# A change to a kernel

A Trainium2 kernel in raw Bass. Each change is traced through the code before it is run; then its result is given, and at the end why.

## The inputs

From the reference program:

~~~python
kernel_name = 'mk_gnn_preln_d4_gnn_r8_08e29d'
~~~

The reference program's inputs, by name, type and shape:

~~~text
x: float32 [12500, 16]
src: int32 [412500]
dst: int32 [412500]
edge_attr_16: float32 [412500, 16]
edge_type_8: int32 [412500]
edge_type_90: int32 [412500]
L0_gnn_W1: float32 [16, 96]
L0_gnn_a_src1: float32 [3, 32]
L0_gnn_a_dst1: float32 [3, 32]
L0_gnn_b1: float32 [96]
L0_gnn_W2: float32 [96, 32]
L0_gnn_a_src2: float32 [1, 32]
L0_gnn_a_dst2: float32 [1, 32]
L0_gnn_b2: float32 [32]
L0_gnn_Wf: float32 [32, 16]
L0_gnn_bf: float32 [16]
L1_gnn_W1: float32 [8, 16, 16]
L1_gnn_root1: float32 [16, 16]
L1_gnn_b1: float32 [16]
L1_gnn_W2: float32 [8, 16, 16]
L1_gnn_root2: float32 [16, 16]
L1_gnn_b2: float32 [16]
L2_gnn_W1: float32 [64, 32]
L2_gnn_b1: float32 [64]
L2_gnn_W2: float32 [16, 64]
L2_gnn_b2: float32 [16]
L3_gnn_Ws: float32 [16, 16]
L3_gnn_Wa: float32 [1, 48]
L3_gnn_weight: float32 [30, 16, 16]
L3_gnn_w_comp: float32 [90, 30]
~~~

## The kernel

This version passes the check below. Parts that the changes do not touch are left out, as marked.

~~~python
from contextlib import ExitStack
import numpy as np
import concourse.bass as bass
from concourse import mybir
F32 = mybir.dt.float32
BF16 = mybir.dt.bfloat16
F16 = mybir.dt.float16
I16 = mybir.dt.int16
I32 = mybir.dt.int32
ALU = mybir.AluOpType
ACT = mybir.ActivationFunctionType
AX = mybir.AxisListType
P = 128
N, FD = 12500, 16
# ... lines 15 to 17 left out
J = 52
EP = 2 * J * -(-E // (P * 2 * J))
NCH = EP // J
# ... lines 21 to 29 left out
NPE = 16
JP = J - NPE
# ... lines 32 to 39 left out
class Stage:
    def __init__(self, nc, name):
        self.nc, self.name, self.stack, self.sems = nc, name, ExitStack(), []
        self.credits = []
    def __enter__(self):
        return self
    def sb(self, name, shape, dt=F32):
        return self.stack.enter_context(self.nc.sbuf_tensor(f"{self.name}_{name}", shape, dt))
    def ps(self, name, shape):
        return self.stack.enter_context(self.nc.psum_tensor(f"{self.name}_{name}", shape, F32))
    def sem(self, name, credit=0):
        s = self.nc.alloc_semaphore(f"{self.name}_{name}")
        self.sems.append(s)
        if credit:
            self.credits.append((s, credit))
        return s
    def grant(self, eng):
        for s, credit in self.credits:
            eng.sem_inc(s, credit)
# ... lines 59 to 63 left out
class Order:
    def __init__(self, eng, sem, base=0):
        self.eng, self.sem, self.base, self.n = eng, sem, base, 0
# ... lines 67 to 156 left out
def split_ids(nc, g, a):
    with Stage(nc, "split") as s:
# ... lines 159 to 164 left out
        with nc.Block() as block:
# ... lines 166 to 177 left out
            def _(dve):
# ... lines 179 to 181 left out
                dve.sem_inc(word_ready, 1)
# ... lines 183 to 192 left out
def gather_by_node(nc, g, name, table, index, width, consume, per_turn):
    with Stage(nc, name) as s:
# ... lines 195 to 199 left out
        with nc.Block() as block:
            @block.gpsimd
            def _(pool):
                with pool.Fori(0, NG // 2) as i:
                    for k in range(2):
                        pool.wait_ge(staged[k], i + 1)
                        pool.sem_inc(g.gate, 1)
# ... lines 207 to 210 left out
            def _(dve):
                with dve.Fori(0, NG // 2) as i:
# ... lines 213 to 224 left out
def node_ranges(nc, g):
    n_rows = P * CSPLIT
    dst_rows = g.dst_d.rearrange("p (k c) -> (p k) c", k=CSPLIT)
    with Stage(nc, "ranges") as r:
        cnt, row_f, row_i = r.sb("cnt", [P, NT]), r.sb("rowf", [P, NT]), r.sb("rowi", [P, NT], I32)
        node_g, cnt_g, seen = r.sb("node", [P, GT]), r.sb("cntg", [P, GT]), r.sb("seen", [P, n_rows])
        with Stage(nc, "heads") as s:
# ... lines 232 to 234 left out
            with nc.Block() as block:
# ... lines 236 to 247 left out
                def _(dve):
# ... lines 249 to 251 left out
                    with dve.Fori(0, NG) as i:
# ... lines 253 to 268 left out
        with Stage(nc, "limits") as s:
# ... lines 270 to 278 left out
            with nc.Block() as block:
# ... lines 280 to 295 left out
                def _(pool):
                    pool.wait_ge(asked, 1)
                    pool.wait_ge(stored, 32)
                    pool.sem_inc(g.gate, 1)
# ... lines 300 to 337 left out
def project(nc, g, name, x, width, weights, cols, table=None, keep=None, put=None, dt=F32):
    if cols <= 512:
        T, per_bank = GT, 512 // cols
        pieces = [(c, c // per_bank, c % per_bank * cols, 0, cols) for c in range(T)]
    else:
        T, most = 1, -(-cols // -(-cols // 512))
        pieces = [(0, n, 0, c, min(most, cols - c)) for n, c in enumerate(range(0, cols, most))]
# ... lines 345 to 349 left out
    with Stage(nc, name) as s:
        rows_in = [s.sb(f"x{k}", [P, T, width]) for k in range(2)]
        turned = [s.sb(f"xt{k}", [width, T * P], dt) for k in range(2)]
        rows_out = [s.sb(f"y{k}", [P, T, cols]) for k in range(2)]
# ... lines 354 to 363 left out
            first = s.sb("first", [P, node_table.shape[1]])
# ... lines 365 to 368 left out
        with nc.Block() as block:
            @block.vector
            def _(dve):
# ... lines 372 to 374 left out
                def turn(i, first=False, last=False):
                    o = Order(dve, dve_o, i * 2)
                    for k in range(2):
# ... lines 378 to 384 left out
                        for n in range(banks):
# ... lines 386 to 389 left out
                            else:
                                t0, m = part[0][0], len(part)
                                ins = dve.tensor_copy(
                                    rows_out[k][:, t0:t0 + m, :],
                                    y_ps[k][n][:, 0:m * cols].rearrange("p (t c) -> p t c", t=m))
# ... lines 395 to 408 left out
                with dve.Fori(1, turns - 1) as i:
# ... lines 410 to 415 left out
            def _(pe):
# ... lines 417 to 433 left out
                with pe.Fori(0, turns - 1) as i:
# ... lines 435 to 437 left out
            def _(act):
                with act.Fori(0, turns) as i:
# ... lines 440 to 447 left out
            def _(sp):
                s.grant(sp)
                with sp.Fori(0, turns) as i:
                    for k in range(2):
                        sp.wait_ge(copied[k], i + 2)
                        if table is None:
                            sp.sem_inc(stored[k], 16)
# ... lines 455 to 464 left out
            def _(pool):
                if expand is None:
                    return
                with pool.Fori(0, turns) as i:
                    for k in range(2):
                        pool.wait_ge(to_put_ready[k], i + 1)
                        pool.sem_inc(g.gate, 1)
                        for t in range(T):
                            pool.indirect_dma_start(expand, rows(row_g[k][:, t:t + 1]), to_put[k][:, t, :], None)\
                                .then_inc(out[k], 16)
                for k in range(2):
                    pool.wait_ge(stored[k], 16 * turns + 16)
                    pool.wait_ge(out[k], 16 * T * turns)
                if put_kept and node_table is not table:
                    pool.wait_ge(by_node_out, 16)
                pool.sem_inc(g.gate, 1)
                pool.indirect_dma_start(first[:, :], None, node_table, rows(g.dst_first[:, :])).then_inc(got, 16)
                pool.wait_ge(ready, 1)
                pool.indirect_dma_start(expand, rows(g.first_row[:, :]), first_v[:, :], None).then_inc(put_first, 16)
                pool.wait_ge(put_first, 16)
def spread(nc, g, name, values, node_table, expand, width):
    w_t = node_table.shape[1]
    with Stage(nc, name) as s:
        vals = [s.sb(f"v{k}", [P, GT, width]) for k in range(2)]
        row_g = [s.sb(f"row{k}", [P, GT], I32) for k in range(2)]
        first = s.sb("first", [P, w_t])
        first_v = s.sb("firstv", [P, width])
        got, ready, put = s.sem("got"), s.sem("ready"), s.sem("put")
        staged = [s.sem(f"staged{k}") for k in range(2)]
        out = [s.sem(f"out{k}") for k in range(2)]
        with nc.Block() as block:
            @block.vector
            def _(dve):
                def turn(i, first):
                    for k in range(2):
                        if not first:
                            dve.wait_ge(out[k], i * (16 * GT))
                        grp = bass.ds((i * 2 + k) * GT, GT)
                        dve.tensor_copy(row_g[k][:, :], g.start_row[:, grp])
                        dve.tensor_copy(vals[k][:, :, :], values[:, grp, :]).then_inc(staged[k], 1)
                turn(0, True)
                with dve.Fori(1, NG // 2) as i:
                    turn(i, False)
                dve.wait_ge(got, 16)
                dve.tensor_copy(first_v[:, :], first[:, w_t - width:w_t]).then_inc(ready, 1)
            @block.gpsimd
            def _(pool):
                pool.indirect_dma_start(first[:, :], None, node_table, rows(g.dst_first[:, :])).then_inc(got, 16)
                with pool.Fori(0, NG // 2) as i:
                    for k in range(2):
                        pool.wait_ge(staged[k], i + 1)
                        pool.sem_inc(g.gate, 1)
                        for c in range(GT):
                            pool.indirect_dma_start(expand, rows(row_g[k][:, c:c + 1]), vals[k][:, c, :], None)\
                                .then_inc(out[k], 16)
                for k in range(2):
                    pool.wait_ge(out[k], 16 * GT * (NG // 2))
                pool.wait_ge(ready, 1)
                pool.indirect_dma_start(expand, rows(g.first_row[:, :]), first_v[:, :], None).then_inc(put, 16)
                pool.wait_ge(put, 16)
def scan_sum(dve, out, keep, values, before):
    return dve.tensor_tensor_scan(out, keep, values, before, ALU.mult, ALU.add)
# ... lines 527 to 534 stand in the diff
        self.keep = [e[0][:, :, :].rearrange("p j o -> p (j o)") for e in self.extra]
        self.sums = [s.sb(f"sums{k}", [P, J, sums_w]) for k in range(2)]
        self.index_in, self.extra_in, self.gathered, self.used, self.done, self.stored = (
            [s.sem(f"{n}{k}", c) for k in range(2)] for n, c in
            (("index_in", 0), ("extra_in", 0), ("gathered", 0), ("used", 0), ("done", 1), ("stored", 16)))
        self.stage = s
    def load(self, sp):
        self.stage.grant(sp)
        def turn(i, first):
            for k in range(2):
                if not first:
                    sp.wait_ge(self.gathered[k], i * (16 * self.cols))
                sp.dma_start(self.index[k][:, :], chunk(self.index_d, i, k)).then_inc(self.index_in[k], 16)
                sp.wait_ge(self.done[k], i + 1)
                for n, e in enumerate(self.extras):
                    sp.dma_start(self.extra[k][n][:, :, :], chunk(e, i, k)).then_inc(self.extra_in[k], 16)
        turn(0, True)
        with sp.Fori(1, NCH // 2) as i:
            turn(i, False)
    def wait_to_gather(self, pool, turn, k):
        pool.wait_ge(self.done[k], turn + 1)
        pool.wait_ge(self.index_in[k], turn * 16 + 16)
    def gather_column(self, pool, table, k, j):
        pool.indirect_dma_start(self.rows[k][:, j, :], None, table, rows(self.index[k][:, j:j + 1]))\
            .then_inc(self.gathered[k], 16)
    def gather_chunk(self, pool, g, table, turn, k):
# ... lines 561 to 569 stand in the diff
        act.wait_ge(self.done[k], i + 2)
        act.dma_start(chunk(acc, i, k), self.sums[k][:, :, :]).then_inc(self.stored[k], 16)
    def all_stored(self, act):
        for k in range(2):
            act.wait_ge(self.stored[k], 16 * (NCH // 2) + 16)
    def wait_rows(self, dve, i, k):
        dve.wait_ge(self.gathered[k], i * (16 * self.cols) + 16 * self.cols)
    def wait_extra(self, dve, i, k):
        dve.wait_ge(self.extra_in[k], (i + 1) * (16 * len(self.extras)))
class SplitTable:
    def __init__(self, s, sources, width, rest=None):
        self.sources, self.width = sources, width
        self.parts = s.sb("parts", [P, 3, NLO, width, NHI], BF16)
        n = NHI * NLO * width
        rest = s.sb("restt", [P, n])[:, :] if rest is None else rest[:, 0:n]
        self.rest = rest.rearrange("p (h k f) -> p h k f", h=NHI, k=NLO)
        self.ready = s.sem("parts_ready")
    def split(self, dve, o):
        rest = self.rest
        if NT < NLO * NHI:
            o.link(dve.memset(rest, 0.0))
        at = 0
        for t in self.sources:
            w = t.shape[2]
            o.step(dve.tensor_copy(rest.rearrange("p h k f -> p (h k) f")[:, 0:NT, at:at + w], t))
            at += w
        assert at == self.width
        dve.wait_ge(o.sem, o.base + o.n)
        for n in range(3):
            for k in range(NLO):
                part, one = self.parts[:, n, k, :, :].rearrange("p f h -> p h f"), self.rest[:, :, k, :]
                o.link(dve.tensor_copy(part, one))
                if n < 2:
                    o.step(dve.tensor_tensor(one, one, part, ALU.subtract))
            if n < 2:
                dve.wait_ge(o.sem, o.base + o.n)
        dve.sem_inc(self.ready, 1)
    def column(self, part, k):
        return self.parts[:, part, k, :, :].rearrange("p f h -> p (f h)")
class At:
    def __init__(self, turn, k):
        self.turn, self.k, self.c = turn, k, turn * 2 + k
    def next(self):
        return At(self.turn, 1) if self.k == 0 else At(self.turn + 1, 0)
    def prev(self):
        return At(self.turn, 0) if self.k == 1 else At(self.turn - 1, 1)
    def is_first(self):
        return isinstance(self.turn, int) and self.turn == 0
class Finder:
    def __init__(self, s, g, sources, width, columns, room, rest=None):
        self.g, self.width, self.columns = g, width, columns
        self.first_col, self.groups, self.halves = J - columns, columns // QC, columns // 2
        self.table = SplitTable(s, sources, width, rest)
        self.low = [s.sb(f"low{k}", [P, columns * P], F16) for k in range(2)]
        self.low_hot = [s.sb(f"lowhot{k}", [P, NLO, QC * P], BF16) for k in range(2)]
        self.high = [s.sb(f"high{k}", [P, columns]) for k in range(2)]
        self.high_hot = [s.sb(f"highhot{k}", [P, columns, NHI]) for k in range(2)]
        self.picked = s.sb("picked", [P, 2, width, NHI])
        self.found_ps = [s.ps(f"found{k}", [P, 2, room]) for k in range(2)]
        self.low_built, self.high_built, self.found, self.taken = (
            s.sem(n) for n in ("low_built", "high_built", "found", "taken"))
        self.low_in, self.high_in = ([s.sem(f"{n}{k}") for k in range(2)] for n in ("low_in", "high_in"))
        self.low_v = g.low_d.rearrange("(c m) -> c m", m=J * P)
# ... lines 633 to 641 left out
    def build_low(self, dve, a, q, fresh=False):
# ... lines 643 to 651 left out
    def spread_high(self, dve, o, a):
# ... lines 653 to 657 left out
        dve.sem_inc(self.high_built, 1)
    def take(self, dve, o, a, n, into, fresh=False):
# ... lines 660 to 664 left out
        o.link(dve.tensor_tensor(self.picked[:, :, :, :],
                                 self.found_ps[n % 2][:, :, 0:size].rearrange("p c (f h) -> p c f h", f=self.width),
                                 self.high_hot[a.k][:, 2 * n:2 * n + 2, :].unsqueeze(2)
                                 .to_broadcast([P, 2, self.width, NHI]), ALU.mult))
        j = self.first_col + 2 * n
        dve.tensor_reduce(into[a.k][:, j:j + 2, 0:self.width], self.picked[:, :, :, :], AX.X, ALU.add)\
            .then_inc(self.taken, 1)
    def fetch(self, dve, o, a, n, into, first=False, last=False):
        if n > 0:
            self.take(dve, o, a, n - 1, into, fresh=first and n == 1)
        elif not first:
            self.take(dve, o, a.prev(), self.halves - 1, into)
        if n % 2 == 0:
            q = n // 2 + 1
            if q < self.groups:
                self.build_low(dve, a, q, fresh=first and q < 2)
            elif not last:
                self.build_low(dve, a.next(), 0)
    def all_taken(self, dve, a):
        dve.wait_ge(self.taken, a.c * self.halves + self.halves)
    def find(self, pe, a, n, first=False):
        H = a.c * self.halves + n
        if n % 2 == 0:
            pe.wait_ge(self.low_built, a.c * self.groups + n // 2 + 1)
        if not (first and n < 2):
            pe.wait_ge(self.taken, H - 1)
        hot = self.low_hot[(a.k * self.groups + n // 2) % 2]
        for c in range(2):
            col = (n % 2) * 2 + c
            for part in range(3):
                for k in range(NLO):
                    last = pe.matmul(self.found_ps[n % 2][:, c, 0:self.width * NHI], hot[:, k, col * P:(col + 1) * P],
                                     self.table.column(part, k), start=part == 0 and k == 0,
                                     stop=part == 2 and k == NLO - 1)
        last.then_inc(self.found, 1)
def attention_pass(nc, g, name, heads, width, columns, sources, table, expand, sums_d, kinds=False, to_zero=()):
    by_edge_z, by_source_z = to_zero or ((), ())
    hw = heads * width
    sw = hw + 2 * heads
    W = width + heads
    JG = J - columns
    with Stage(nc, name) as s:
        rows_t = [s.sb(f"rows{k}", [P, J, table.shape[1]]) for k in range(2)]
        index = [s.sb(f"index{k}", [P, J], I32) for k in range(2)]
        keep_in = [s.sb(f"keep{k}", [P, J]) for k in range(2)]
        dst_in = [s.sb(f"dstin{k}", [P, J, heads]) for k in range(2)]
        kind_in = [s.sb(f"kind{k}", [P, J]) for k in range(2)] if kinds else None
        sums = [s.sb(f"sums{k}", [P, J, sums_d.shape[1]]) for k in range(2)]
        scaled = s.sb("scaled", [P, J, heads, width])
        hot = s.sb("hot", [P, J, R8]) if kinds else None
        dst_part = [s.sb(f"dst{k}", [P, J, heads]) for k in range(2)]
        top = [s.sb(f"top{k}", [P, J + 1, heads]) for k in range(2)]
        e_, penalty = s.sb("e", [P, J, heads]), s.sb("penalty", [P, J])
        drop, factor = s.sb("drop", [P, 2, J, heads]), s.sb("factor", [P, 2, J, heads])
        f = Finder(s, g, sources, W, columns, 256 if W * NHI <= 256 else 512)
        last_step = f.halves - 1
        misc_ps = s.ps("miscp", [P, 512])
        keep_ps, count_ps = misc_ps[:, 0:J], misc_ps[:, J:J + R8]
        decay_ps, weight_ps = (misc_ps[:, n:n + J * heads].rearrange("p (j h) -> p j h", h=heads)
                               for n in (J + R8, J + R8 + J * heads))
        dve_o, rows_used, done, dropped, raised = (s.sem(n) for n in ("dve", "rows_used", "done", "dropped", "raised"))
# ... lines 726 to 731 stand in the diff
                                        [t.shape[0] * t.shape[1] // P for t in by_source_z])])
            zero_ready, zeroed_whole, zeroed = s.sem("zero_ready"), s.sem("zeroed_whole"), s.sem("zeroed")
        with nc.Block() as block:
            @block.sync
            def _(sp):
                def turn(a, fresh=False):
                    i, k = a.turn, a.k
                    if not fresh:
                        sp.wait_ge(gathered[k], i * (16 * JG))
                    sp.dma_start(index[k][:, :], chunk(g.src_id, i, k)).then_inc(index_in[k], 16)
                    f.load(sp, a, fresh)
                    if not fresh:
                        sp.wait_ge(done, a.c - 1)
                    sp.dma_start(keep_in[k][:, :], chunk(g.keep_d, i, k)).then_inc(edges_in[k], 16)
                    sp.dma_start(dst_in[k][:, :, :], chunk(by_edge(expand), i, k)).then_inc(edges_in[k], 16)
                    if kinds:
                        sp.dma_start(kind_in[k][:, :], chunk(g.type8_d, i, k)).then_inc(edges_in[k], 16)
                for k in range(2):
                    turn(At(0, k), fresh=True)
                with sp.Fori(1, NCH // 2) as i:
                    for k in range(2):
                        turn(At(i, k))
            @block.gpsimd
            def _(pool):
                def gather(a, fresh=False):
                    if not fresh:
                        pool.wait_ge(rows_used, a.c - 1)
# ... lines 759 to 764 stand in the diff
                    gather(At(0, k), fresh=True)
                with pool.Fori(1, NCH // 2) as i:
                    for k in range(2):
                        gather(At(i, k))
            @block.vector
            def _(dve):
                o = Order(dve, dve_o)
                dve.memset(dst_part[1][:, J - 1, :], 0.0)
                dve.memset(top[1][:, J, :], 0.0)
                if to_zero:
                    dve.memset(zero[:, :], 0.0).then_inc(zero_ready, 1)
                dve.tensor_copy(count_ps, g.count_f[:, 0:R8])
                o.link(dve.memset(sums[1][:, J - 1, :], 0.0))
                f.table.split(dve, o)
                def weigh(o, a):
                    i, k = a.turn, a.k
                    dve.wait_ge(edges_in[k], i * (16 * loads) + 16 * loads)
                    o.link(dve.tensor_copy(keep_ps, keep_in[k][:, :]))
                    for h in range(heads):
                        scan_sum(dve, dst_part[k][:, :, h], keep_ps, dst_in[k][:, :, h],
                                 dst_part[1 - k][:, J - 1, h:h + 1])
                    dve.tensor_scalar(penalty[:, :], keep_in[k][:, :], -1.0, BIG, ALU.add, ALU.mult)
                    if kinds:
                        o.step(dve.tensor_tensor(hot[:, :, :], count_ps.unsqueeze(1).to_broadcast([P, J, R8]),
                                                 kind_in[k][:, :].unsqueeze(2).to_broadcast([P, J, R8]),
                                                 ALU.is_equal))
                    o.link(dve.tensor_copy(top[k][:, 0, :], top[1 - k][:, J, :]))
                    dve.wait_ge(gathered[k], i * (16 * JG) + 16 * JG)
                    f.all_taken(dve, a)
                    o.link(dve.tensor_tensor(e_[:, :, :], rows_t[k][:, :, width:W], dst_part[k][:, :, :], ALU.add))
                    o.link(dve.scalar_tensor_tensor(e_[:, :, :], e_[:, :, :], SLOPE, e_[:, :, :], ALU.mult, ALU.max))
                    for h in range(heads):
                        last = scan_max(dve, top[k][:, 1:J + 1, h], penalty[:, :], e_[:, :, h], top[k][:, 0, h:h + 1])
                    o.link(last)
                    dve.tensor_tensor(drop[:, 1, :, :], e_[:, :, :], top[k][:, 1:J + 1, :], ALU.subtract)
                    o.link(dve.tensor_tensor(drop[:, 0, :, :], top[k][:, 0:J, :], top[k][:, 1:J + 1, :],
                                             ALU.subtract))
                    dve.tensor_scalar(drop[:, 0, :, :], drop[:, 0, :, :], 0.0, None, ALU.min).then_inc(dropped, 1)
                def scale(o, a):
                    k = a.k
                    dve.wait_ge(raised, a.c + 1)
                    o.step(dve.tensor_copy(weight_ps, factor[:, 1, :, :]))
                    o.link(dve.tensor_tensor(decay_ps, factor[:, 0, :, :],
                                             keep_ps.unsqueeze(2).to_broadcast([P, J, heads]), ALU.mult))
                    for h in range(heads):
                        last = dve.tensor_tensor(scaled[:, :, h, :], rows_t[k][:, :, 0:width],
                                                 weight_ps[:, :, h].unsqueeze(2).to_broadcast([P, J, width]),
                                                 ALU.mult)
                    o.link(last)
                    dve.sem_inc(rows_used, 1)
                    if not a.is_first():
                        dve.wait_ge(stored[k], a.turn * 16)
                    o.step(dve.tensor_copy(sums[k][:, :, hw + heads:sw], top[k][:, 1:J + 1, :]))
                def add_up(o, a, step):
                    k = a.k
                    out, before = sums[k], sums[1 - k]
                    scans = hw + heads + (R8 if kinds else 0)
                    share = -(-scans // (last_step - 1))
                    for n in range((step - 2) * share, min(scans, (step - 1) * share)):
                        if n < hw:
                            c, decay, values = n, decay_ps[:, :, n // width], scaled[:, :, n // width, n % width]
                        elif n < hw + heads:
# ... lines 827 to 830 left out
                    if step == last_step:
                        o.link(last)
                        dve.sem_inc(done, 1)
                def turn(o, a, fetches=True, first=False, last=False):
                    old = a.prev()
                    for n in range(f.halves):
                        if fetches:
                            f.fetch(dve, o, a, n, rows_t, first, last)
                        elif n == 0:
# ... lines 840 to 846 left out
                        elif n == 1:
# ... lines 848 to 855 left out
                base, per = o.n, 2 * (f.halves + 12 + (1 if kinds else 0))
                with dve.Fori(1, NCH // 2 - 1) as i:
# ... lines 858 to 865 left out
            def _(pe):
# ... lines 867 to 871 left out
                with pe.Fori(1, NCH // 2) as i:
# ... lines 873 to 876 left out
            def _(act):
# ... lines 878 to 883 left out
                with act.Fori(0, NCH // 2) as i:
# ... lines 885 to 1052 left out
def finish_attention(nc, g, name, sums_d, table, bias, heads, width, into, counts=None, shared=False):
    hw = heads * width
    sw = hw + 2 * heads
    with Stage(nc, name) as s:
# ... lines 1057 to 1074 left out
        with nc.Block() as block:
            @block.sync
            def _(sp):
                with sp.Fori(0, NG // 2) as i:
# ... lines 1079 to 1083 left out
            def _(pool):
                with pool.Fori(0, NG // 2) as i:
                    for k in range(2):
                        pool.wait_ge(staged[k], i + 1)
                        pool.sem_inc(g.gate, 1)
# ... lines 1089 to 1092 left out
            def _(dve):
# ... lines 1094 to 1138 left out
                with dve.Fori(0, NG // 2 - 1) as i:
# ... lines 1140 to 1148 left out
            def _(act):
                with act.Fori(0, NG // 2) as i:
# ... lines 1151 to 1158 left out
def project_hidden(nc, g, name, mid, mid_w, w_in, b_in, hid, w_out, cols, table, kept, expand):
# ... lines 1160 to 1162 left out
    with Stage(nc, name) as s:
        turned, low, high = (s.sb(n, [mid_w if n == "turned" else hid, GT * P]) for n in ("turned", "low", "high"))
        bent = [s.sb(f"bent{k}", [hid, GT * P]) for k in range(2)]
        rows_out = [s.sb(f"y{k}", [P, GT, cols]) for k in range(2)]
        to_put = [s.sb(f"v{k}", [P, GT, vw]) for k in range(2)]
        row_g = [s.sb(f"row{k}", [P, GT], I32) for k in range(2)]
        first, first_v = s.sb("first", [P, cols]), s.sb("firstv", [P, vw])
        turned_ps = [s.ps(f"turnedp{n}", [P, C0]) for n in range(2)]
        hid_ps = [s.ps(f"hidp{n}", [P, C0]) for n in range(2)]
        y_ps = s.ps("yp", [P, GT * cols])
# ... lines 1173 to 1178 left out
        with nc.Block() as block:
            @block.tensor
            def _(pe):
                def project(G):
# ... lines 1183 to 1185 left out
                    for t in range(GT):
                        last = pe.matmul(y_ps[:, t * cols:(t + 1) * cols], bent[G % 2][:, t * P:(t + 1) * P],
# ... lines 1188 to 1218 left out
            def _(dve):
                o = Order(dve, dve_o)
                def take(G):
                    k, grp = G % 2, slice(G * GT, (G + 1) * GT)
                    dve.wait_ge(y_ready, G + 1)
                    if G > 1:
                        dve.wait_ge(stored[k], G // 2 * 16)
                        dve.wait_ge(out[k], G // 2 * (16 * GT))
                    o.link(dve.tensor_copy(rows_out[k][:, :, :], y_ps[:, :].rearrange("p (t c) -> p t c", t=GT)))
                    dve.sem_inc(y_taken, 1)
                    dve.tensor_copy(kept[:, grp, :], rows_out[k][:, :, :])
                    dve.tensor_copy(row_g[k][:, :], g.start_row[:, grp])
                    dve.tensor_copy(to_put[k][:, :, :], rows_out[k][:, :, cols - vw:]).then_inc(to_put_ready, 1)
                for G in range(NG):
                    dve.wait_ge(hid_ready, G + 1)
                    if G > 0:
                        dve.wait_ge(bent_ready, G)
                    for n, (at, w) in enumerate(spans):
                        dve.tensor_scalar(low[:, at:at + w], hid_ps[n][0:hid, 0:w], b_in[0:hid, :], 0.0, ALU.add,
                                          ALU.min)
                        last = dve.tensor_scalar(high[:, at:at + w], hid_ps[n][0:hid, 0:w], b_in[0:hid, :], 0.0,
                                                 ALU.add, ALU.max)
                    o.link(last)
                    dve.sem_inc(split, 2)
                    if G > 0:
                        take(G - 1)
                    o.link(dve.tensor_scalar(high[:, :], high[:, :], SELU_SCALE, -sa, ALU.mult, ALU.add))
                    dve.wait_ge(raised, G + 1)
                    dve.scalar_tensor_tensor(bent[G % 2][:, :], low[:, :], sa, high[:, :], ALU.mult, ALU.add)\
                        .then_inc(bent_ready, 1)
                take(NG - 1)
                dve.wait_ge(got, 16)
                dve.tensor_copy(first_v[:, :], first[:, cols - vw:]).then_inc(ready, 1)
            @block.sync
            def _(sp):
                for G in range(NG):
                    k = G % 2
                    sp.wait_ge(to_put_ready, G + 1)
                    sp.dma_start(by_node(table)[:, G * GT:(G + 1) * GT, :], rows_out[k][:, :, :]).then_inc(stored[k], 16)
                for k in range(2):
                    sp.wait_ge(stored[k], 16 * (NG // 2))
            @block.gpsimd
            def _(pool):
                for G in range(NG):
                    k = G % 2
                    pool.wait_ge(to_put_ready, G + 1)
                    for t in range(GT):
                        pool.indirect_dma_start(expand, rows(row_g[k][:, t:t + 1]), to_put[k][:, t, :], None)\
                            .then_inc(out[k], 16)
                for k in range(2):
                    pool.wait_ge(stored[k], 16 * (NG // 2))
                    pool.wait_ge(out[k], 16 * GT * (NG // 2))
                pool.indirect_dma_start(first[:, :], None, table, rows(g.dst_first[:, :])).then_inc(got, 16)
                pool.wait_ge(ready, 1)
                pool.indirect_dma_start(expand, rows(g.first_row[:, :]), first_v[:, :], None).then_inc(put_first, 16)
                pool.wait_ge(put_first, 16)
def relation_pass(nc, g, name, table, index_d, sums_d, h, spread_w, expand=None):
    first = expand is not None
    extras = [by_edge(g.keep_t), by_edge(g.high_t), by_edge(g.type8_t)] + (
        [by_edge(expand)] if first else [by_edge(g.norm_t)]) + [by_edge(t) for t in (g.lane_t, g.tile_t)]
    JH = J // 2
# ... lines 1280 to 1286 stand in the diff
        high_hot = [s.sb(f"highhot{k}", [P, NPE, NHI]) for k in range(2)]
        picked = s.sb("picked", [P, QC, FD, NHI])
        h_row = [s.sb(f"hrow{k}", [P, QC * FD]) for k in range(2)]
        h_col = [s.sb(f"hcol{k}", [QC * FD, P]) for k in range(2)]
        by_kind = s.sb("bykind", [P, QC, FD, R8])
        inv = [s.sb(f"inv{k}", [P, J, R8]) for k in range(2)]
        hot = [s.sb(f"hot{k}", [P, J, R8]) for k in range(2)]
        norm = [s.sb(f"norm{k}", [P, J]) for k in range(2)]
        found_ps = [s.ps(f"found{k}", [P, QC, 256]) for k in range(2)]
        turned_ps, kinds_ps = s.ps("turnedp", [P, P]), s.ps("kindsp", [P, QC, FD, R8])
        hot_in = s.sb("hotin", [P, J, R8]) if first else None
        misc_ps, spare_ps = s.ps("miscp", [P, 512]), s.ps("sparep", [P, 512])
        keep_ps, scale_ps = ([misc_ps[:, n + k * J:n + (k + 1) * J] for k in range(2)] for n in (0, 2 * J))
        count_ps = misc_ps[:, 4 * J:4 * J + P]
        hist = spare_ps[:, 0:NT]
        hot_ps = hot_in[:, :, :].rearrange("p j r -> p (j r)") if first else \
            misc_ps[:, 4 * J + P:4 * J + P + NPE * R8]
        dve_o = s.sem("dve")
        (low_built, found, taken, turned, copied, kinds_ready, weighed, spread_in) = (
            s.sem(n) for n in ("low_built", "found", "taken", "turned", "copied", "kinds_ready", "weighed", "spread"))
        low_in = [s.sem(f"low_in{k}") for k in range(2)]
        norm_ready = [s.sem(f"norm_ready{k}") for k in range(2)]
        norm_stored = [s.sem(f"norm_out{k}", 16) for k in range(2)]
        lo_hot = [s.sb(f"lo{k}", [P, JH, P], BF16) for k in range(2)]
        hi_hot = [s.sb(f"hi{k}", [P, JH, NT], BF16) for k in range(2)]
        none = s.sb("none", [P, P], BF16)
        none_ready, counted = s.sem("none_ready"), s.sem("counted")
        hot_ready = [s.sem(f"hot{k}") for k in range(2)]
        hot_used = [s.sem(f"hot_used{k}", 1) for k in range(2)]
        acc = by_edge(sums_d)
        norm_d = g.norm_t.rearrange("(p j) o -> p (j o)", p=P)
        low_v = g.low_d.rearrange("(c m) -> c m", m=J * P)
        G_END = NCH * NQ
        with nc.Block() as block:
            @block.sync
            def _(sp):
                b.stage.grant(sp)
                def turn(i, k, fresh):
                    if not fresh:
                        sp.wait_ge(b.gathered[k], i * (16 * JP))
                    sp.dma_start(b.index[k][:, :], chunk(b.index_d, i, k)).then_inc(b.index_in[k], 16)
                    if not fresh:
                        sp.wait_ge(low_built, i * (2 * NQ) + (k - 1) * NQ)
                    sp.dma_start(low[k][:, :], low_v[bass.ds(i * 2 + k, 1), JP * P:J * P].rearrange("o m -> (o m)")
                                 .partition_broadcast(P)).then_inc(low_in[k], 16)
                    if not fresh:
                        sp.wait_ge(b.done[k], i + 1)
                    for n, e in enumerate(b.extras):
                        sp.dma_start(b.extra[k][n][:, :, :], chunk(e, i, k)).then_inc(b.extra_in[k], 16)
                for k in range(2):
                    turn(0, k, True)
                with sp.Fori(1, NCH // 2) as i:
                    for k in range(2):
                        turn(i, k, False)
            @block.gpsimd
            def _(pool):
                b.gather(pool, g, table)
            @block.vector
            def _(dve):
                o = Order(dve, dve_o)
                dve.memset(inv[1][:, J - 1, :], 0.0)
                dve.memset(none[:, :], 0.0).then_inc(none_ready, 1)
# ... lines 1349 to 1374 left out
                def weigh(o, G, k, q):
                    dve.wait_ge(dve_o, o.base + o.n)
                    dve.wait_ge(kinds_ready, G + 1)
                    dve.tensor_tensor(by_kind[:, :, :, :], kinds_ps[:, :, :, :],
                                      hot[k][:, JP + q * QC:JP + (q + 1) * QC, :].unsqueeze(2)
                                      .to_broadcast([P, QC, FD, R8]), ALU.mult).then_inc(weighed, 1)
                def gather_kinds(o, G, k, q):
                    dve.wait_ge(weighed, G + 1)
                    o.step(dve.tensor_reduce(b.rows[k][:, JP + q * QC:JP + (q + 1) * QC, :],
                                             by_kind[:, :, :, :], AX.X, ALU.add))
                def prepare(o, i, k):
# ... lines 1386 to 1388 left out
                    o.step(dve.tensor_tensor(high_hot[k][:, :, :],
                                             count_ps[:, 0:NHI].unsqueeze(1).to_broadcast([P, NPE, NHI]),
                                             high[:, JP:].unsqueeze(2).to_broadcast([P, NPE, NHI]), ALU.is_equal))
                    some = slice(0 if first else JP, J)
# ... lines 1393 to 1406 left out
                    else:
                        scale = b.extra[k][3][:, :, :].rearrange("p j o -> p (j o)")
                        o.link(dve.tensor_tensor(hot[k][:, JP:, :], hot_v,
                                                 scale[:, JP:].unsqueeze(2).to_broadcast([P, NPE, R8]), ALU.mult))
# ... lines 1411 to 1420 left out
                def finish(o, i, k):
                    rows_, sums = b.rows[k], b.sums[k]
                    b.wait_rows(dve, i, k)
                    o.link(dve.tensor_tensor(rows_[:, 0:JP, :], rows_[:, 0:JP, :],
                                             scale_ps[k][:, 0:JP].unsqueeze(2).to_broadcast([P, JP, FD]), ALU.mult))
# ... lines 1426 to 1469 left out
                with dve.Fori(1, NCH // 2 - 1) as i:
# ... lines 1471 to 1479 left out
            def _(pe):
# ... lines 1481 to 1500 left out
                def turn_rows(G, q, fresh=False):
# ... lines 1502 to 1504 left out
                    pe.sem_inc(g.gate, 1)
# ... lines 1506 to 1523 left out
                with pe.Fori(1, NCH // 2) as i:
# ... lines 1525 to 1530 left out
            def _(act):
# ... lines 1532 to 1548 left out
                with act.Fori(1, NCH // 2) as i:
# ... lines 1550 to 1630 left out
def sheaf_pass(nc, g, name, w1, w2, b1, b2, values, table, expand, sums_d):
    F2, W = 2 * FD, FD + 1
    MW = FD + 2
    with Stage(nc, name) as s:
# ... lines 1635 to 1672 left out
        index_in, low_in, high_in_s, edges_in, gathered, stored, placed = (
            [s.sem(f"{n}{k}") for k in range(2)] for n in ("index_in", "low_in", "high_in", "edges_in", "gathered",
# ... lines 1675 to 1683 left out
        with nc.Block() as block:
            @block.sync
            def _(sp):
                s.grant(sp)
                def turn(a, fresh=False):
                    i, k, c = a.turn, a.k, a.c
                    if not fresh:
                        sp.wait_ge(gathered[k], i * (16 * SJP))
# ... lines 1692 to 1705 left out
                with sp.Fori(1, NCH // 2) as i:
# ... lines 1707 to 1709 left out
            def _(pool):
                def ready_to_gather(a, fresh=False):
# ... lines 1712 to 1714 left out
                    pool.sem_inc(g.gate, 1)
                def gather(a, j):
                    pool.indirect_dma_start(rows_t[a.k][:, j, :], None, table, rows(index[a.k][:, j:j + 1]))\
                        .then_inc(gathered[a.k], 16)
                def scatters(a, first=False, gathers=None):
# ... lines 1720 to 1723 left out
                    pool.sem_inc(g.gate, 1)
                    for j in range(J):
                        r = j % NSUM
                        if not (first and j < NSUM):
                            pool.wait_ge(summed[k][r], i * (16 * per_table) + 16 * (j // NSUM))
                            pool.sem_inc(g.gate, 1)
# ... lines 1730 to 1733 left out
                        if j == J // 2 and not (first and k == 0):
# ... lines 1735 to 1737 left out
                            pool.sem_inc(to_add_free[b.k], 1)
# ... lines 1739 to 1745 left out
                with pool.Fori(1, NCH // 2 - 2) as i:
# ... lines 1747 to 1755 left out
            def _(dve):
# ... lines 1757 to 1778 left out
                def spread_high(o, a):
# ... lines 1780 to 1785 left out
                    dve.sem_inc(high_built, 1)
# ... lines 1787 to 1797 left out
                def fetch(o, a, n, first=False, last=False):
                    if n > 0:
                        take(o, a, n - 1, fresh=first and n == 1)
                    elif not first:
                        take(o, a.prev(), SN - 1)
                    if n % 2 == 0:
# ... lines 1804 to 1806 left out
                        elif not last:
                            build_low(a.next(), 0)
                def begin(o, a):
# ... lines 1810 to 1816 left out
                    dve.wait_ge(gathered[k], i * (16 * SJP) + 16 * SJP)
# ... lines 1818 to 1822 left out
                    dve.sem_inc(ends_ready, 1)
# ... lines 1824 to 1827 left out
                def compare(o, a, js):
# ... lines 1829 to 1833 left out
                    if js.stop == J:
# ... lines 1835 to 1837 left out
                        dve.sem_inc(same_ready, 1)
                def reflect(o, a, part):
# ... lines 1840 to 1847 left out
                    elif part == 2:
# ... lines 1849 to 1851 left out
                    elif part == 3:
# ... lines 1853 to 1855 left out
                    elif part == 4:
# ... lines 1857 to 1859 left out
                    elif part == 5:
# ... lines 1861 to 1864 left out
                        dve.sem_inc(cut, 1)
                    else:
# ... lines 1867 to 1870 left out
                        dve.sem_inc(cut, 1)
                def sum_by_dst(o, a, first=False):
# ... lines 1873 to 1879 left out
                    dve.sem_inc(summed_dst, 1)
# ... lines 1881 to 1890 left out
                def turn(o, a, fetches=True, reflects=True, moves=True, last=False):
                    nxt, old = a.next(), a.prev()
                    for n in range(SN):
# ... lines 1894 to 1904 left out
                        if reflects and n == 8:
                            sum_by_dst(o, old, first=isinstance(old.turn, int) and old.turn == 0)
# ... lines 1907 to 1922 left out
                with dve.Fori(1, NCH // 2 - 2) as i:
# ... lines 1924 to 1933 left out
            def _(pe):
# ... lines 1935 to 1987 left out
                def turn(a, fetches=True, reflects=True, moves=True, first=False):
                    nxt, old = a.next(), a.prev()
                    for n in range(SN):
# ... lines 1991 to 1998 left out
                        if reflects and 9 <= n <= 12:
                            add_alike(old, n - 9, first=isinstance(old.turn, int) and old.c == 0)
# ... lines 2001 to 2004 left out
                with pe.Fori(1, NCH // 2 - 1) as i:
# ... lines 2006 to 2011 left out
            def _(act):
# ... lines 2013 to 2025 left out
                def shorten(a, n):
                    act.wait_ge(cut, a.c * 3 + n + 1)
                    if n == 0 and not (isinstance(a.turn, int) and a.c == 0):
# ... lines 2029 to 2059 left out
                with act.Fori(1, NCH // 2) as i:
# ... lines 2061 to 2181 left out
def split_operands(nc, g, name, h, h_parts, w, w_parts):
    cols = w.shape[1]
    with Stage(nc, name) as s:
        short_h, rest_h = s.sb("shorth", [P, NT, FD], BF16), s.sb("resth", [P, NT, FD])
        short_w, long_w, rest_w = [s.sb(f"shortw{n}", [FD, cols], BF16) for n in range(3)], s.sb("longw", [FD, cols]), \
            s.sb("restw", [FD, cols])
# ... lines 2188 to 2215 left out
def typed_attention_pass(nc, g, name, table, expand, attr, attr_w, sums_d):
    with Stage(nc, name) as s:
        b = EdgeBuffers(s, g, FD + 1, g.idx90_d, [by_edge(g.keep_t), by_edge(expand), attr], FD)
# ... lines 2219 to 2223 left out
        with nc.Block() as block:
# ... lines 2225 to 2231 left out
            def _(dve):
# ... lines 2233 to 2237 left out
                with dve.Fori(0, NCH // 2) as i:
# ... lines 2239 to 2264 left out
            def _(act):
                with act.Fori(0, NCH // 2) as i:
# ... lines 2267 to 2294 left out
def attention_layers(nc, a, g):
    with Stage(nc, "gat") as s:
# ... lines 2297 to 2325 left out
        with Stage(nc, "gat1n") as t:
# ... lines 2327 to 2332 left out
            attention_pass(nc, g, "gat2_e", h2, c2, 12, [kept[:, :, 0:33]], table2, g.expand["att2"], sums2,
                           kinds=True)
# ... lines 2335 to 2341 left out
def relation_layers(nc, a, g):
    with Stage(nc, "rgcn") as s:
# ... lines 2344 to 2358 left out
        with Stage(nc, "rgcn_t"):
            with nc.Block() as block:
                @block.vector
                def _(dve):
                    for raw, out in zip(raw_w, spread_w):
                        for c in range(QC):
                            cols = slice(c * R8 * FD, (c + 1) * R8 * FD)
                            dve.tensor_copy(out[:, cols].rearrange("p (o r) -> p o r", r=R8),
                                            raw[:, cols].rearrange("p (r o) -> p o r", r=R8))
# ... lines 2368 to 2381 left out
        table = g.dram("sheaf_t", [NP, FD + 1])
# ... lines 2383 to 2399 left out
        table, part_d = g.dram("typed_t", [NP, M]), g.dram("typed_dst", [NP, 1])
# ... lines 2401 to 2417 left out
def declare(nc, a, g, w):
    sb = w.sb
# ... lines 2420 to 2424 left out
    g.gate = w.sem("gate")
# ... lines 2426 to 2493 left out
~~~

## The check

Each version is built for the chip and then run in the instruction-level simulator with its race detector on. The run must end, and the outputs must be finite and agree with the reference within bounds. A version can fail by a data race, a semaphore race, a deadlock, NaN or inf, wrong values, a read of memory that it has not written, or a refusal by the build. The simulator fills memory that was never written with NaN and refuses most reads of bytes that still belong to an earlier tile.

## Change 1, to the kernel above

~~~diff
--- before.py
+++ after.py
@@ -527,8 +527,10 @@
 def scan_max(dve, out, penalty, values, before):
     return dve.tensor_tensor_scan(out, penalty, values, before, ALU.add, ALU.max)
 class EdgeBuffers:
-    def __init__(self, s, g, table_w, index_d, extras, sums_w, cols=J):
-        self.index_d, self.extras, self.cols = index_d, extras, cols
+    def __init__(self, s, g, table_w, index_d, extras, sums_w, cols=J, space=None):
+        self.index_d, self.extras, self.cols, self.space = index_d, extras, cols, space
+        self.spacer = s.sb("spacer", [P, 400]) if space == "time" else None
+        self.spaced = s.sem("spaced")
         self.rows = [s.sb(f"rows{k}", [P, J, table_w]) for k in range(2)]
         self.index = [s.sb(f"index{k}", [P, J], I32) for k in range(2)]
         self.extra = [[s.sb(f"extra{n}{k}", [P, J, e.shape[2]]) for n, e in enumerate(extras)] for k in range(2)]
@@ -561,9 +563,19 @@
         self.wait_to_gather(pool, turn, k)
         pool.sem_inc(g.gate, 1)
         for j in range(self.cols):
+            if self.space == "landed" and j > 0 and j % 2 == 0:
+                pool.wait_ge(self.gathered[k], turn * (16 * self.cols) + 16 * j)
+                pool.sem_inc(g.gate, 1)
+            elif self.space == "time":
+                if not (isinstance(turn, int) and turn == 0 and k == 0 and j == 0):
+                    pool.wait_ge(self.spaced, (turn * 2 + k) * self.cols + j)
+                pool.sem_inc(g.gate, 1)
+                pool.memset(self.spacer[:, :], 0.0).then_inc(self.spaced, 1)
             self.gather_column(pool, table, k, j)
     def gather(self, pool, g, table):
-        with pool.Fori(0, NCH // 2) as i:
+        for k in range(2):
+            self.gather_chunk(pool, g, table, 0, k)
+        with pool.Fori(1, NCH // 2) as i:
             for k in range(2):
                 self.gather_chunk(pool, g, table, i, k)
     def store_chunk(self, act, acc, i, k):
@@ -726,6 +738,7 @@
         index_in, edges_in, gathered, stored = ([s.sem(f"{n}{k}") for k in range(2)]
                                                 for n in ("index_in", "edges_in", "gathered", "stored"))
         acc = by_edge(sums_d)
+        spacer, spaced = s.sb("spacer", [P, 1]), s.sem("spaced")
         loads = 3 if kinds else 2
         if to_zero:
             zero = s.sb("zero", [P, max([NT * t.shape[1] for t in by_edge_z] +
@@ -759,6 +772,14 @@
                     pool.wait_ge(index_in[a.k], a.turn * 16 + 16)
                     pool.sem_inc(g.gate, 1)
                     for j in range(JG):
+                        if not kinds:
+                            if not (fresh and a.k == 0 and j == 0):
+                                pool.wait_ge(spaced, a.c * JG + j)
+                            pool.sem_inc(g.gate, 1)
+                            pool.memset(spacer[:, :], 0.0).then_inc(spaced, 1)
+                        elif j % 8 == 0 and j > 0:
+                            pool.wait_ge(gathered[a.k], a.turn * (16 * JG) + 16 * j)
+                            pool.sem_inc(g.gate, 1)
                         pool.indirect_dma_start(rows_t[a.k][:, j, :], None, table, rows(index[a.k][:, j:j + 1]))\
                             .then_inc(gathered[a.k], 16)
                 for k in range(2):
@@ -1280,7 +1301,7 @@
     counted_js = slice(0, JH) if first else slice(JH, J)
     W1, W2 = 2 * NHI * FD, QC * R8 * FD
     with Stage(nc, name) as s:
-        b = EdgeBuffers(s, g, FD, index_d, extras, FD, JP)
+        b = EdgeBuffers(s, g, FD, index_d, extras, FD, JP, "landed" if first else "time")
         short = SplitTable(s, [h[:, :, :]], FD)
         low = [s.sb(f"low{k}", [P, NPE * P], F16) for k in range(2)]
         low_hot = [s.sb(f"lowhot{k}", [P, NLO, QC * P], BF16) for k in range(2)]
~~~

### Trace

1. The hunks in order.
 - `EdgeBuffers.__init__` gains `space`, a `[P, 400]` F32 `spacer` only for `"time"`, and a semaphore `spaced` always.
 - `gather_chunk` gains two branches per column: `"landed"` waits on `gathered[k]`, `"time"` waits on `spaced` and does a Pool memset of `spacer`.
 - `gather` peels turn 0 out of the loop.
 - `attention_pass` gains `spacer` `[P, 1]` and `spaced`.
 - Its Pool `gather` does a memset and a wait on `spaced` per column when `not kinds`. Otherwise it waits on `gathered[a.k]` every eighth column.
 - `relation_pass` passes `"landed"` when `first`, else `"time"`.

2. Peeling in `gather`. Before, `Fori(0, NCH // 2)` ran k = 0, 1. Now turn 0 runs with the integer 0, then the loop runs from 1. With turn 0, `wait_to_gather` asks `done[k] >= 1` and `index_in[k] >= 16`. `done` has credit 1, and `b.stage.grant(sp)` or `self.stage.grant(sp)` gives it. The index load on SP gives 16. For turn 1 the waits are `done >= 2` and `index_in >= 32`, as before. The sequence of gathers is unchanged: each chunk appears once.

3. The `"landed"` waits, with cols = JP = 52 - 16 = 36. Could the wait be for more than has been issued? In turn 0, k = 0, the first wait is at j = 2 for 32. Columns 0 and 1 are issued, giving 2 × 16 = 32. The last wait is j = 34 for 544, with 34 columns issued. In turn 5, j = 10, the target is 5 × 576 + 160 = 3040, and the issued total on `gathered[k]` is 5 × 36 + 10 = 190 gathers, or 3040. The target is always the complete sum of what has been issued, so it is reachable.

4. Could that wait be met by different increments? The Trainium skill's DMA page warns that two DMAs in flight on one semaphore make a partial count ambiguous. Here the wait asks for every increment issued so far, and Pool itself issues the later ones only after the wait. No later DMA can fill the count. The other waiters ask `i * (16 * self.cols) + 16 * self.cols` on DVE and `i * (16 * JP)` on SP. Those are full-chunk totals, and the next chunk on the same k stays behind `done[k]`. The meaning of those thresholds is preserved.

5. The `"time"` branch. Each column does one memset with `.then_inc(self.spaced, 1)`. At turn 0, k = 0, j = 0 there is no wait and the count is 0. At j = 1 the wait is for 1, with one memset issued. At turn 0, k = 1, j = 0 the wait is for 36, with 36 issued. At turn 1, k = 0, j = 0 it is (2 + 0) × 36 = 72, with 72 issued. At the last chunk's j = 35, the target is (NCH - 1) × 36 + 35, which equals the memsets before it. Each wait is exact, and only Pool both raises and waits on it. No cycle is possible.

6. Does `spacer` race with itself? The skill's GPSIMD page says consecutive Pool instructions are not a barrier between the cores. Each memset is preceded by the wait for the previous one's completion, so the writes are ordered. Nothing reads `spacer`. A memset of F32 SBUF on Pool is a listed Pool operation, and it touches no PSUM.

7. Does the memset between the waits and the gather weaken the gather? The row-buffer and index waits come first on the same Pool stream. The memset writes only `spacer`, so the indirect DMA keeps its order behind `done` and `index_in`. The added `pool.sem_inc(g.gate, 1)` follows each new wait. For the very first column the gate increment from the chunk's start also precedes. No printed line waits on `g.gate`.

8. `attention_pass`, `not kinds`. JG = J - columns. The target is `a.c * JG + j`, with `a.c = turn * 2 + k`. `fresh` is set only for `At(0, k)`, and the guard skips only k = 0, j = 0. For k = 1, j = 0 the target is JG with JG memsets issued. In the loop, i = 1, k = 0 gives 2 × JG, with 2 × JG issued. That closes with the same arithmetic as step 5.

9. `attention_pass`, `kinds`. The printed call has columns = 12, so JG = 40. Waits come at j = 8, 16, 24, 32 for 128, 256, 384, 512 in turn 0. Turn 3, j = 8 gives 3 × 640 + 128 = 2048, and the issued gathers are 120 + 8 = 128, or 2048. The DVE wait at 640 per turn is unaffected. Pool does not depend on DVE partway through a chunk, so holding it until its own DMAs land blocks nobody for ever.

10. Could the slower gathers deadlock DVE? DVE waits `gathered[k]` in `weigh`. Pool's chunk needs `rows_used >= a.c - 1`, which does not depend on the chunk being gathered. Only delay is added.

11. Space. `spacer` in the `"time"` pass takes 400 × 4 = 1600 bytes per partition. The passes with `first` hold `hot_in` of 52 × 8 × 4 = 1664 bytes, which the `"time"` pass does not. All other printed buffers are shared, apart from the widths of `expand` and `norm_t`. The `norm_t` view is used as `p j o -> p (j o)` over J columns, so its width is 1 and cannot exceed that of `expand`. The `"time"` pass therefore stays under the `first` pass that already fits, as far as the printed lines show. `attention_pass` grows by 4 bytes before padding. The total there cannot be formed.

12. Names and semaphores. `spaced` and `spacer` get the stage name as prefix. `EdgeBuffers` and `attention_pass` do not share one stage, and no other printed use of either name exists. One semaphore per stage is added. Counts on `spaced` are one per column against 16 per column on `gathered[k]`, which counts half the chunks, so `spaced` stays well below it.

13. End of stage. The final memset's increment has no later wait on `spaced`. Could a clear at stage exit overtake it? The lines of `Stage` exit (59 to 63) and the block's closing are left out, so this cannot be settled here. The final gather follows that memset on Pool and must land before DVE can finish the chunk, which leaves a long gap, though not a formal order.

14. Weighing. All new thresholds equal the increments issued before them, no shared data is newly touched, and the space fits by comparison. The riskiest new access is the repeated memset of `spacer`, closed by `pool.wait_ge(self.spaced, (turn * 2 + k) * self.cols + j)`. The residue is the unawaited last increment, which would show as a semaphore race if nothing at the exit ordered it before a clear. The forecast is a pass.

Verdict before the run: it passes the check (chance of passing: 84 in 100).

### Result

The version passed the check. It also gave the right result on a Trainium2 chip.

## Why change 1 passed

A near version failed with a semaphore race:

~~~text
SemaphoreRace: Pool (I-11037) waits for semaphore $106 rgcn0_e_gathered0 >= 16, which can be met by Pool (I-11032) (incremented it to 16) and also by Pool (I-11035) (incremented it to 32): on hardware the wait may pass after either.
~~~

From that version to this one:

~~~diff
--- before.py
+++ after.py
@@ -564,10 +564,11 @@
         pool.sem_inc(g.gate, 1)
         for j in range(self.cols):
-            if self.space == "landed" and j > 1:
-                pool.wait_ge(self.gathered[k], turn * (16 * self.cols) + 16 * (j - 1))
+            if self.space == "landed" and j > 0 and j % 2 == 0:
+                pool.wait_ge(self.gathered[k], turn * (16 * self.cols) + 16 * j)
                 pool.sem_inc(g.gate, 1)
             elif self.space == "time":
                 if not (isinstance(turn, int) and turn == 0 and k == 0 and j == 0):
                     pool.wait_ge(self.spaced, (turn * 2 + k) * self.cols + j)
+                pool.sem_inc(g.gate, 1)
                 pool.memset(self.spacer[:, :], 0.0).then_inc(self.spaced, 1)
             self.gather_column(pool, table, k, j)
@@ -775,6 +776,7 @@
                             if not (fresh and a.k == 0 and j == 0):
                                 pool.wait_ge(spaced, a.c * JG + j)
+                            pool.sem_inc(g.gate, 1)
                             pool.memset(spacer[:, :], 0.0).then_inc(spaced, 1)
-                        elif j % 4 == 0 and j > 0:
+                        elif j % 8 == 0 and j > 0:
                             pool.wait_ge(gathered[a.k], a.turn * (16 * JG) + 16 * j)
                             pool.sem_inc(g.gate, 1)
~~~

The most fragile place is the "landed" wait inside a chunk, because it reads a partial count of `gathered[k]` while gathers that raise it are in flight. Here it runs only on even `j` and asks for `turn * (16 * self.cols) + 16 * j`. That is the total of every gather already issued on that semaphore. At turn 0, `j` = 2, columns 0 and 1 are out and the wait is for 32, so both must have landed. Pool issues column 2 only afterwards.

The near version used `j > 1` with `16 * (j - 1)`. At turn 0, `j` = 2 it asked for 16 with the same two gathers outstanding. The message shows exactly this: `rgcn0_e_gathered0 >= 16`, met by I-11032 at 16 and also by I-11035 at 32.

The rule behind the message: among gathers that share one semaphore, an increment that the wait does not count must be ordered after the wait or after the increments that it counts, and two gathers in flight have no such order. The Trainium skill's DMA page supports it for the chip, since engines finish independently and two DMAs in flight on one semaphore can fill each other's count.

The same form, `16 * j` with `j` issued, closes the `kinds` wait. The `spaced` waits likewise equal the memsets already issued. What the near version's missing gate increment in the `"time"` branch would have caused is not run.

The trace in hindsight. The forecast was right. Steps 3 and 4 decided it: step 3 shows the target equals all issued increments (32 at `j` = 2, 544 at `j` = 34, 3040 at turn 5, `j` = 10), and step 4 turns that into the absence of an ambiguous increment. Steps 5, 8 and 9 recount correctly, 72 and 2048 included. Step 4 is thin for the SP wait: what holds the next chunk behind it is `index_in`, raised by a load SP issues after that wait.

Step 13 rested on the left-out `Stage` exit. The pass settles that the checker reports no race on the unawaited last `spaced` increment, and that step 11's space comparison fits. The chip run gave the right result, without proving the exit ordering.

To carry over. When a wait is added inside a series of DMAs that share one semaphore, check that its threshold equals the sum of all increments issued so far, or that each issued increment beyond it is ordered after the ones it counts.
